# A change to a kernel

A Trainium2 kernel in raw Bass. Each change is traced through the code before it is run; then its result is given, and at the end why.

## The inputs

The reference program's inputs, by name, type and shape:

~~~text
L0_attn_x: float32 [16, 256, 128]
L0_attn_W_qkv: float32 [3072, 128]
L0_attn_b_qkv: float32 [3072]
L0_attn_W_o: float32 [128, 1024]
L0_attn_b_o: float32 [128]
L0_ffn_w_gate: int32 [384, 128]
L0_ffn_w_up: int32 [384, 128]
L0_ffn_w_down: int32 [128, 384]
L1_attn_W_qkv: float32 [128, 384]
L1_attn_b_qkv: float32 [384]
L1_attn_W_out: float32 [128, 128]
L1_attn_b_out: float32 [128]
L1_ffn_w_gate: int32 [384, 128]
L1_ffn_w_up: int32 [384, 128]
L1_ffn_w_down: int32 [128, 384]
L2_attn_Wq: float32 [128, 128]
L2_attn_Wk: float32 [128, 128]
L2_attn_Wv: float32 [128, 128]
L2_ffn_router_w: float32 [128, 4]
L2_ffn_router_b: float32 [4]
L2_ffn_wq: float32 [4, 128, 128]
L2_ffn_bq: float32 [4, 128]
L2_ffn_wk: float32 [4, 128, 128]
L2_ffn_bk: float32 [4, 128]
L2_ffn_wv: float32 [4, 128, 128]
L2_ffn_bv: float32 [4, 128]
L2_ffn_wo: float32 [4, 128, 128]
L2_ffn_bo: float32 [4, 128]
L3_attn_qkv_w: float32 [128, 384]
L3_attn_qkv_b: float32 [384]
L3_attn_out_w: float32 [128, 128]
L3_attn_out_b: float32 [128]
L3_ffn_k0: bool [256, 512]
L3_ffn_k1: bool [512, 512]
L3_ffn_k2: bool [512, 128]
L3_ffn_s0: float32 []
L3_ffn_s1: float32 []
L3_ffn_s2: float32 []
~~~

## The kernel

This version passes the check below. Parts that the changes do not touch are left out, as marked.

~~~python
from contextlib import ExitStack
import numpy as np
import concourse.bass as bass
from concourse import mybir
F32 = mybir.dt.float32
BF16 = mybir.dt.bfloat16
I32 = mybir.dt.int32
U8 = mybir.dt.uint8
ALU = mybir.AluOpType
ACT = mybir.ActivationFunctionType
AX_X = mybir.AxisListType.X
P = 128
D = 128
BATCHES = 16
SEQ = 256
TILES = BATCHES * SEQ // P
GROUPS = 8
LN_EPS = 1e-5
HEADS = 16
HD = 8
SLOT = 32
# ... lines 22 to 27 left out
EXPERTS = 4
# ... lines 29 to 32 left out
FREQS = D // 2 + 1
HIDDEN = 384
HCH = HIDDEN // P
FF3 = 512
NEG = -1e30
class Plan:
    def __init__(self, jobs, weights, unroll, first, rounds, drain, misc_uses=()):
        self.jobs, self.weights, self.unroll, self.first = jobs, weights, unroll, first
        self.rounds, self.drain, self.misc_uses = rounds, drain, misc_uses
# ... lines 42 to 52 stand in the diff
        self.ctx = ctx
def stage(nc, ctx, name):
    held = []
    def sem(n):
        held.append(ctx.enter_context(nc.semaphore(f"{name}_{n}")))
        return held[-1]
    def sb(n, shape, dt=F32):
        return ctx.enter_context(nc.sbuf_tensor(f"{name}_{n}", shape, dt))
# ... lines 61 to 63 left out
            def _(sp):
                for h in held:
                    sp.sem_clear(h)
# ... lines 67 to 76 left out
def batch_stats(dve, m, b):
    for t in range(2):
        last = dve.bn_stats(m.stats2[:, b, t, :], m.x32[:, b, t, :])
    return last
def group_stats(dve, m, g):
    for k in range(4):
        last = dve.bn_stats(m.stats4[:, g, k, :], m.x4[:, g, k, :])
    return last
def layer_norm(nc, m, name, rms=False, add_to_x=False, first=False, meanwhile=None):
    with ExitStack() as ctx:
        sem, sb, begin = stage(nc, ctx, name)
        stats = m.stats
        small = sb("small", [P, 8, TILES])
        xn = sb("xn", [P, 2, 4, D])
        turned = [ctx.enter_context(nc.psum_tensor(f"{name}_turned{k}", [P, 512], F32)) for k in range(2)]
        by_group = lambda a: a.rearrange("p (g k) -> p g k", k=4)
        mean, dif, var, root, rstd, tmp, guarded, shift = (small[:, k, :] for k in range(8))
        stats_done, dve_step, guarded_ready, root_ready = sem("stats_done"), sem("dve_step"), sem("guarded_ready"), sem("root_ready")
        xn_ready, turned_ready, xT_written, x_added = sem("xn_ready"), sem("turned_ready"), sem("xT_written"), sem("x_added")
        block = begin()
# ... lines 97 to 99 left out
        def _(dve):
            if first:
                with dve.Fori(0, GROUPS // 2) as r:
                    for k in range(8):
                        last = dve.bn_stats(stats[:, :, :].rearrange("p (r k) c -> p r k c", k=8)[:, r, k, :],
# ... lines 105 to 108 left out
            def then_wait(ins):
                n[0] += 1
                ins.then_inc(dve_step, 1)
                dve.wait_ge(dve_step, n[0])
            even, odd = stats[:, :, 1], stats[:, :, 4]
            dve.tensor_tensor(dif, even, odd, ALU.subtract).then_inc(dve_step, 1)
            dve.tensor_tensor(mean, even, odd, ALU.add).then_inc(dve_step, 1)
            n[0] = 2
            dve.wait_ge(dve_step, 2)
            dve.tensor_tensor(tmp, dif, dif, ALU.mult).then_inc(dve_step, 1)
            n[0] = 3
            then_wait(dve.tensor_tensor(var, stats[:, :, 2], stats[:, :, 5], ALU.add))
            then_wait(dve.scalar_tensor_tensor(out=var, in0=tmp, scalar=float(D // 4), in1=var, op0=ALU.mult, op1=ALU.add))
            if rms:
                then_wait(dve.tensor_scalar(guarded, var, (1.0 + RMS_EPS) / D, RMS_EPS * LN_EPS, ALU.mult, ALU.add))
            else:
                then_wait(dve.tensor_scalar(guarded, var, 1.0 / D, LN_EPS, ALU.mult, ALU.add))
            dve.tensor_scalar(mean, mean, 0.5, None, ALU.mult).then_inc(guarded_ready, 1)
            dve.wait_ge(guarded_ready, 1)
            dve.wait_ge(root_ready, 1)
            then_wait(dve.reciprocal(rstd, root))
            then_wait(dve.tensor_tensor(tmp, rstd, rstd, ALU.mult))
            then_wait(dve.tensor_tensor(tmp, tmp, guarded, ALU.mult))
            then_wait(dve.tensor_scalar(tmp, tmp, -0.5, 1.5, ALU.mult, ALU.add))
            then_wait(dve.tensor_tensor(rstd, rstd, tmp, ALU.mult))
            def group(b, turns):
                g = b if turns is None else turns * 2 + (b + 2)
                if turns is not None:
                    dve.wait_ge(turned_ready, turns * 2 + (b + 1))
                    if add_to_x:
                        dve.wait_ge(x_added, turns * 2 + (b + 1))
                for k in range(4):
                    last = dve.tensor_scalar(xn[:, b, k, :], m.x4[:, g, k, :], by_group(mean)[:, g, k:k + 1], by_group(rstd)[:, g, k:k + 1],
                                             ALU.subtract, ALU.mult)
                last.then_inc(xn_ready, 1)
                if add_to_x:
                    dve.wait_ge(xn_ready, b + 1 if turns is None else turns * 2 + (b + 3))
                    dve.tensor_tensor(m.xg[:, g, :], m.xg[:, g, :], xn[:, b, :, :].rearrange("p k d -> p (k d)"), ALU.add).then_inc(x_added, 1)
            in_pairs(dve, group)
        @block.scalar
        def _(act):
            act.wait_ge(dve_step, 6)
            act.activation(root, guarded, ACT.Sqrt).then_inc(root_ready, 1)
            with act.Fori(0, GROUPS // 2) as r:
                for b in range(2):
                    act.wait_ge(turned_ready, r * 2 + (b + 1))
                    act.activation(m.xT8[:, r * 2 + b, :], turned[b][:, :], ACT.Copy).then_inc(xT_written, 1)
        @block.tensor
        def _(pe):
            def group(b, turns):
                pe.wait_ge(xn_ready, b + 1 if turns is None else turns * 2 + (b + 3))
                if turns is not None:
                    pe.wait_ge(xT_written, turns * 2 + (b + 1))
                for k in range(4):
# ... lines 163 to 168 stand in the diff
        self.turns = turns
        self.past = turns * plan.unroll if turns is not None else 0
    def has(self, off):
        return 0 <= self.at + off < self.plan.jobs
    def known(self, off, least=0):
        return self.at + off >= least
    def n(self, off, per=1, plus=0):
        return self.past * per + ((self.at + off) * per + plus)
    def parity(self, off):
        return (self.at + off) % 2
    def quarter(self, off):
        return (self.at + off) % 4
    def expert(self, off):
        return (self.at + off) % self.plan.weights
    def batch(self, off):
        b = (self.at + off) // self.plan.weights
        return b if self.turns is None else self.turns * (self.plan.unroll // self.plan.weights) + b
# ... lines 186 to 189 left out
        step = self.at + off - uses[mine][1]
# ... lines 191 to 194 left out
def wait_alone(engine, sem, value, passed):
    engine.wait_ge(sem, value)
    engine.sem_inc(passed, 1)
def pipeline(engine, plan, step):
    for at in range(-LEAD, plan.first):
        step(Step(plan, at, None))
    with engine.Fori(0, plan.rounds) as turns:
        for u in range(plan.unroll):
            step(Step(plan, plan.first + u, turns))
    for at in range(plan.first + plan.rounds * plan.unroll, plan.jobs + plan.drain):
        step(Step(plan, at, None))
def attention8(nc, m, name, w, weights=1, rotary=False, masked=False, clear_mask=False):
    jobs, unroll, first = BATCHES * weights, 4, 4
    plan = Plan(jobs, weights, unroll, first, rounds=(jobs - LEAD - first) // unroll, drain=2)
    plan.misc_uses = [("qk", 3)] + ([("qk2", 3)] if rotary else []) + [("o", -2), ("m", 0), ("y", -2), ("out", -2), ("v", 0)]
    with ExitStack() as ctx:
        sem, sb, begin = stage(nc, ctx, name)
# ... lines 212 to 214 left out
        turned = sb("turned", [P, 2, SEQ]) if rotary else None
# ... lines 216 to 228 left out
        psT = [ctx.enter_context(nc.psum_tensor(f"{name}_psT{k}", [P, 512], F32)) for k in range(2)]
        psO = [ctx.enter_context(nc.psum_tensor(f"{name}_psO{k}", [P, 512], F32)) for k in range(2)]
        shared = [ctx.enter_context(nc.psum_tensor(f"{name}_shared{k}", [P, 512], F32)) for k in range(2)]
        scratch = nc.dram_tensor(f"{name}_scratch", (2, 2, 6, P, SEQ), BF16, kind="Internal").ap()
        stats_done = sem("stats_done")
        ones_set, mask_cleared, tokens_ready = sem("ones_set"), sem("mask_cleared"), sem("tokens_ready")
        sp_passed, pool_passed = sem("sp_passed"), sem("pool_passed")
        misc_full = [sem("misc_full0"), sem("misc_full1")]
        misc_taken = [sem("misc_taken0"), sem("misc_taken1")]
        turned_ready, raw_ready, high_ready = sem("turned_ready"), sem("raw_ready"), sem("high_ready")
# ... lines 239 to 260 left out
        block = begin()
# ... lines 262 to 297 left out
            def step(s):
                if s.has(2):
                    stacks(s)
                if s.has(0):
                    max_rows(s)
                if s.has(3):
                    save(s)
# ... lines 305 to 527 left out
            def step(s):
                for u in range(HEADS):
                    if s.has(1):
                        maxima(s, u)
                    if u == 3 and s.has(-2):
                        normalise(s)
                    if u == 10 and s.has(-2):
                        add_output(s)
                    if u == 11 and s.has(-2) and s.expert(-2) == weights - 1:
                        output_stats(s)
                    if u == 13 and s.has(0):
                        write_values(s)
# ... lines 540 to 546 left out
            def turn(s):
                for which in range(2):
                    wait_taken_alone(pool, s, ("qk", "qk2")[which], 3, pool_passed)
                    pool.tensor_tensor(raw[:, which, :, :], raw[:, which, :, :], w.tables[:, which, :, :], ALU.mult).then_inc(turned_ready, 1)
                wait_alone(pool, turned_ready, s.n(3, 3, 2), pool_passed)
                if s.known(3, 1):
                    wait_alone(pool, rest_ready, s.n(3), pool_passed)
                pool.tensor_tensor(turned[:, :, :], raw[:, 0, :, :], raw[:, 1, :, :], ALU.add).then_inc(turned_ready, 1)
                wait_alone(pool, turned_ready, s.n(3, 3, 3), pool_passed)
# ... lines 556 to 589 left out
            def step(s):
                if s.has(0):
                    split_max(s)
                if s.has(3):
                    split(s)
                if s.has(4):
                    tokens(s)
            pipeline(pool, plan, step)
def attention64(nc, m, w):
    jobs = BATCHES * L0_PAIRS
    plan = Plan(jobs=jobs, weights=L0_PAIRS, unroll=L0_PAIRS, first=L0_PAIRS + 2,
                           rounds=BATCHES - 2, drain=2)
    with ExitStack() as ctx:
        sem, sb, begin = stage(nc, ctx, "a64")
# ... lines 604 to 613 left out
        pb = lambda n: ctx.enter_context(nc.psum_tensor(f"a64_{n}", [P, 512], F32))
# ... lines 615 to 621 left out
        out_step, pool_passed, stats_done = sem("out_step"), sem("pool_passed"), sem("stats_done")
        block = begin()
        @block.sync
        def _(sp):
            for dst, src in m.later_loads:
                sp.dma_start(dst, src).then_inc(m.rest_loaded, 16)
        @block.gpsimd
        def _(pool):
            def step(s):
                if s.has(2) and (s.at + 2) % L0_PAIRS == 0:
                    if s.known(2, 1):
                        wait_alone(pool, v_projected, s.n(2), pool_passed)
                    pool.tensor_copy(xcur[:, :], m.xT16[:, s.batch(2), :]).then_inc(tokens_ready, 1)
                if s.has(-1):
                    wait_alone(pool, rsum_ready, s.n(-1, 1, 1), pool_passed)
                    if s.known(-1, 2):
                        wait_alone(pool, pv_ready, s.n(-1, 1, -1), pool_passed)
                    pool.tensor_tensor(vr[:, s.parity(-1), :, :], v[:, s.parity(-1), :, :],
                                       rsum[:, s.parity(-1), :].unsqueeze(2).to_broadcast([P, 4, L0_HD]), ALU.mult).then_inc(vr_ready, 1)
            pipeline(pool, plan, step)
        @block.tensor
        def _(pe):
# ... lines 644 to 688 left out
            def project_out(s):
# ... lines 690 to 697 left out
                if p == L0_PAIRS - 1:
                    for t in range(2):
                        mm = pe.matmul(psX[:, t * D:(t + 1) * D], m.ones[:, :], w.bo[:, :], start=False, stop=True, skip_group_check=True)
                    mm.then_inc(out_done, 1)
            def step(s):
                if s.has(0):
                    scores(s)
                if s.has(1):
                    project(s)
                if s.has(-2):
                    project_out(s)
                if s.has(-1):
                    prob_values(s)
            pipeline(pe, plan, step)
        @block.scalar
        def _(act):
            def step(s):
# ... lines 715 to 724 left out
                if s.has(-1):
# ... lines 726 to 728 left out
                    act.activation(zT[:, s.parity(-1), :], psZ[:, 0:SEQ], ACT.Copy).then_inc(zT_ready, 1)
            pipeline(act, plan, step)
        @block.vector
        def _(dve):
            dve.wait_ge(m.l0_loaded, m.l0_loads)
            def step(s):
# ... lines 735 to 747 left out
                if s.has(0):
# ... lines 749 to 751 left out
                    dve.reciprocal(rsum[:, s.parity(0), :], sums[:, s.parity(0), :]).then_inc(rsum_ready, 1)
                if s.has(-2) and s.expert(-2) == L0_PAIRS - 1:
                    b = s.batch(-2)
                    dve.wait_ge(out_done, b + 1)
                    dve.tensor_tensor(m.x16[:, b, :], psX[:, 0:SEQ], m.x16[:, b, :], ALU.add).then_inc(x_updated, 1)
                    dve.wait_ge(x_updated, b + 1)
                    batch_stats(dve, m, b).then_inc(stats_done, 1)
            def take_kv(s):
# ... lines 760 to 763 left out
                dve.tensor_scalar(qT[:, c, :], psQ[:, 0:SEQ], w.bqk[:, p, 0:1], None, ALU.add).then_inc(q_ready, 1)
                dve.tensor_scalar(kT[:, c, :], psQ[:, SEQ:512], w.bqk[:, p, 1:2], None, ALU.add).then_inc(k_ready, 1)
# ... lines 766 to 768 left out
                dve.tensor_tensor(v[:, c, :, :].rearrange("p (h t) d -> p t h d", h=2),
                                  psV[:, 0:SEQ].rearrange("p (t h d) -> p t h d", t=2, h=2),
                                  w.bv[:, p * P:(p + 1) * P].rearrange("p (h d) -> p h d", h=2).unsqueeze(1).to_broadcast([P, 2, 2, L0_HD]),
                                  ALU.add).then_inc(v_ready, 1)
            pipeline(dve, plan, step)
def swiglu(nc, m, name, w):
    with ExitStack() as ctx:
# ... lines 776 to 800 stand in the diff
                        if s.known(-1, 2):
                            pe.wait_ge(x_updated, s.n(-1, 1, -1))
                        for t in range(4):
                            for k in range(HCH):
                                mm = pe.matmul(out[h][:, t * D:(t + 1) * D], hidden[:, h, k, t * P:(t + 1) * P], w.down[:, k, :],
                                               start=(k == 0), stop=(k == HCH - 1))
                        mm.then_inc(out_ready, 1)
# ... lines 808 to 832 stand in the diff
                        dve.tensor_tensor(m.xg[:, g, :], out[s.parity(-1)][:, :], m.xg[:, g, :], ALU.add).then_inc(x_updated, 1)
                    if c == 2 and s.has(-1):
                        dve.wait_ge(x_updated, s.n(-1, 1, 1))
                        group_stats(dve, m, s.batch(-1)).then_inc(stats_done, 1)
            pipeline(dve, plan, step)
def sign_mlp(nc, m, w):
    CH = FF3 // P
    with ExitStack() as ctx:
        sem, sb, begin = stage(nc, ctx, "mlp")
# ... lines 842 to 859 stand in the diff
                            pe.wait_ge(x_ready, s.n(1, 1, 1))
                        if s.known(1, 1) or c >= 2:
                            pe.wait_ge(whole0_ready, s.n(1, CH, c - 1))
                        for part in range(3):
                            mm = pe.matmul(banks0[c % 2][:, :], w.k0[:, c * P:(c + 1) * P], xp[:, s.parity(1), part, :],
                                           start=(part == 0), stop=(part == 2))
                        mm.then_inc(p0, 1)
                    if c == 2 and s.has(-1):
# ... lines 868 to 870 left out
                        for t in range(4):
                            for k in range(CH):
                                mm = pe.matmul(out[s.parity(-1)][:, t * D:(t + 1) * D], h1[:, s.parity(-1), k, t * P:(t + 1) * P], w.k2[:, k, :],
                                               start=(k == 0), stop=(k == CH - 1))
                        mm.then_inc(out_ready, 1)
                    if s.has(0):
# ... lines 877 to 880 left out
                        for k in range(CH):
                            for part in range(3):
                                mm = pe.matmul(banks1[c % 2][:, :], w.k1[:, k, c * P:(c + 1) * P], h0p[s.parity(0)][:, k, part, :],
                                               start=(k == 0 and part == 0), stop=(k == CH - 1 and part == 2))
                        mm.then_inc(p1, 1)
# ... lines 886 to 897 stand in the diff
                            act.wait_ge(p1, s.n(1, CH, -CH))
                        if s.known(1, 1) or c >= 2:
                            act.wait_ge(h0_ready, s.n(1, CH, c - 1))
                        act.activation(h0p[s.parity(1)][:, c, 0, :], banks0[c % 2][:, :], ACT.Relu, scale=w.s[:, 0:1])
                        act.activation(whole0[:, c % 2, :], banks0[c % 2][:, :], ACT.Relu, scale=w.s[:, 0:1]).then_inc(whole0_ready, 1)
# ... lines 903 to 919 stand in the diff
                        g = s.batch(-1)
                        dve.wait_ge(out_ready, s.n(-1, 1, 1))
                        dve.scalar_tensor_tensor(out=m.xg[:, g, :], in0=out[s.parity(-1)][:, :], scalar=w.s[:, 2:3], in1=m.xg[:, g, :],
                                                 op0=ALU.mult, op1=ALU.add).then_inc(x_updated, 1)
                    if s.has(1):
                        dve.wait_ge(whole0_ready, s.n(1, CH, c + 1))
# ... lines 926 to 932 stand in the diff
                            dve.wait_ge(out_ready, s.n(0, 1, -1))
                        dve.tensor_scalar(h1[:, s.parity(0), c, :], banks1[c % 2][:, :], w.s[:, 1:2], 0.0, ALU.mult, ALU.max).then_inc(h1_ready, 1)
                    if s.has(1):
                        dve.wait_ge(middle0, s.n(1, CH, c + 1))
                        dve.tensor_tensor(h0p[s.parity(1)][:, c, 2, :], whole0[:, c % 2, :], h0p[s.parity(1)][:, c, 1, :],
# ... lines 938 to 944 stand in the diff
    with ExitStack() as ctx:
        sem, sb, begin = stage(nc, ctx, "fft")
        xcur = sb("xcur", [P, 2, SEQ])
        kqv = sb("kqv", [P, 2, 2, 3 * F2])
        square = sb("square", [P, 2, 2 * F2])
# ... lines 950 to 960 left out
        pb = lambda n: ctx.enter_context(nc.psum_tensor(f"fft_{n}", [P, 512], F32))
        psP, psQ, psC, psX = [pb("psP0"), pb("psP1")], pb("psQ"), pb("psC"), pb("psX")
        tokens_ready, projected, kqv_ready, dve_step, power_ready, size_ready = (
            sem("tokens_ready"), sem("projected"), sem("kqv_ready"), sem("dve_step"), sem("power_ready"), sem("size_ready"))
# ... lines 965 to 967 left out
        pool_passed, across_ready, stats_done = sem("pool_passed"), sem("across_ready"), sem("stats_done")
        block = begin()
        plan = Plan(jobs=BATCHES, weights=1, unroll=2, first=3, rounds=(BATCHES - 6) // 2, drain=0)
# ... lines 971 to 974 left out
        def _(pool):
            def step(s):
                if s.has(3):
                    if s.known(3, 2):
                        wait_alone(pool, projected, s.n(1, 1, 1), pool_passed)
                    pool.tensor_copy(xcur[:, s.parity(3), :], m.xT16[:, s.batch(3), :]).then_inc(tokens_ready, 1)
            pipeline(pool, plan, step)
        @block.tensor
        def _(pe):
            def step(s):
                if s.has(0):
# ... lines 986 to 989 left out
                    for i in range(2):
# ... lines 991 to 993 left out
                        mm = pe.matmul(o[:, P:SEQ], kv[:, a, 1, f], m.upto[:, 0:P], start=False, stop=True, skip_group_check=True)
                    mm.then_inc(total_ready, 1)
                if s.has(2):
# ... lines 997 to 1000 left out
                    for t in range(2):
                        mm = pe.matmul(psP[t][:, 0:3 * F2], xcur[:, c, t * P:(t + 1) * P], w.kqv[:, :], start=True, stop=True)
                    mm.then_inc(projected, 1)
                if s.has(0):
# ... lines 1005 to 1007 left out
                    for t in range(2):
                        for i in range(2):
                            mm = pe.matmul(psX[:, t * D:(t + 1) * D], final[:, i, t * P:(t + 1) * P], w.back[:, i, :], start=(i == 0), stop=(i == 1))
                    mm.then_inc(out_ready, 1)
                if s.has(1):
# ... lines 1013 to 1016 left out
                    for i in range(2):
                        for t in range(2):
                            mm = pe.transpose(psQ[0:FREQS, i * SEQ + t * P:i * SEQ + (t + 1) * P],
# ... lines 1020 to 1099 left out
def router(nc, m, w):
    with ExitStack() as ctx:
        sem, sb, begin = stage(nc, ctx, "router")
# ... lines 1103 to 1114 left out
        psT = ctx.enter_context(nc.psum_tensor("router_psT", [P, 512], F32))
        logits_ready, logitsT_ready, turned, step_done, top_ready, exp_ready, member_ready, counted, mask_ready, mask_turned, maskT_ready, saved = (
            sem(n) for n in ("logits_ready", "logitsT_ready", "turned", "step_done", "top_ready", "exp_ready", "member_ready",
                             "counted", "mask_ready", "mask_turned", "maskT_ready", "saved"))
        block = begin()
        @block.tensor
        def _(pe):
            for g in range(GROUPS):
                if g >= 2:
                    pe.wait_ge(logitsT_ready, g - 1)
                pe.matmul(psL[g % 2][0:EXPERTS, :], w.router[:, :], m.xT8[:, g, :], start=True, stop=True).then_inc(logits_ready, 1)
            pe.wait_ge(logitsT_ready, GROUPS)
            for t in range(TILES):
                mm = pe.transpose(psT[:, EXPERTS * t:EXPERTS * (t + 1)], logitsT[:, t * P:(t + 1) * P], m.identity[0:EXPERTS, 0:EXPERTS])
            mm.then_inc(turned, 1)
            pe.wait_ge(member_ready, 1)
            pe.matmul(psL[0][:, 0:P], m.ones[:, :], member[:, :, :].rearrange("p t e -> p (t e)"), start=True, stop=True).then_inc(counted, 1)
            pe.wait_ge(mask_ready, 1)
            pe.transpose(psL[1][:, 0:P], mask[:, :, :, :].rearrange("p t b e -> p (t b e)"), m.identity[:, :]).then_inc(mask_turned, 1)
        @block.scalar
        def _(act):
            for g in range(GROUPS):
                act.wait_ge(logits_ready, g + 1)
                act.activation(logitsT[:, g * 512:(g + 1) * 512], psL[g % 2][0:EXPERTS, :], ACT.Identity, bias=w.router_b[:, 0:1]).then_inc(logitsT_ready, 1)
            act.wait_ge(top_ready, 1)
            act.activation(prob[:, :, :], lg[:, :, :], ACT.Exp).then_inc(exp_ready, 1)
            act.wait_ge(mask_turned, 1)
            act.activation(maskT[:, :], psL[1][:, 0:P], ACT.Copy).then_inc(maskT_ready, 1)
        @block.sync
        def _(sp):
            sp.wait_ge(maskT_ready, 1)
            for t in range(2):
                rows = slice(t * BATCHES * EXPERTS, (t + 1) * BATCHES * EXPERTS)
                sp.dma_start(m.mask_dram.rearrange("b e k -> (b e) k")[:, t * P:(t + 1) * P], maskT[rows, :]).then_inc(saved, 16)
            sp.wait_ge(saved, 32)
        @block.vector
        def _(dve):
# ... lines 1152 to 1172 left out
            for e in range(EXPERTS):
                last = dve.tensor_tensor(rank[:, :, e], compare[:, 3 * e, :], compare[:, 3 * e + 1, :], ALU.add)
            chain(last)
            for e in range(EXPERTS):
                last = dve.tensor_tensor(rank[:, :, e], rank[:, :, e], compare[:, 3 * e + 2, :], ALU.add)
# ... lines 1178 to 1183 left out
            for t in range(2):
                last = dve.tensor_tensor(anyone[:, :, t, :], counts[:, :, 0, :], counts[:, :, 1, :], ALU.add)
# ... lines 1186 to 1193 left out
    def _(pool):
        pool.memset(m.ones_bf[:, :], 1.0).then_inc(ones_ready, 1)
        pool.memset(m.stackq[:, :, :, :], 0.0).then_inc(stacks_zero, 1)
        pool.memset(m.stackk[:, :, :, :], 0.0).then_inc(stacks_zero, 1)
    @block.sync
    def _(sp):
        sp.wait_ge(ones_ready, 1)
        sp.wait_ge(stacks_zero, 2)
        rows = []
        for r in (0, GROUP_ROWS):
            rows += [m.stackq[r + MASK_ROW:r + MASK_ROW + 1, :, :, :], m.stackk[r + MAX_ROW:r + MAX_ROW + 1, :, :, :],
                     m.stackk[r + MAX_ROW + 1:r + MAX_ROW + 2, :, :, :]]
        for row in rows:
            sp.dma_start(row, m.ones_bf[:, 0:4 * PAIRS * SEQ // P]).then_inc(rows_set, 16)
        sp.wait_ge(rows_set, 16 * len(rows))
def load(nc, m, a):
    W = Weights
    ctx = m.ctx
    sb = lambda n, s, dt=F32: ctx.enter_context(nc.sbuf_tensor(n, s, dt))
    x = sb("x", [P, TILES, D])
    m.x4 = x[:, :, :].rearrange("p (g k) d -> p g k d", k=4)
# ... lines 1215 to 1218 left out
    m.xT8 = xT[:, :].rearrange("p (g n) -> p g n", n=512)
    m.xT16 = xT[:, :].rearrange("p (b n) -> p b n", n=SEQ)
    m.identity, m.identity_bf, m.ones = sb("identity", [P, P]), sb("identity_bf", [P, P], BF16), sb("ones", [P, P])
    m.causal, m.upto = sb("causal", [P, P], BF16), sb("upto", [P, SEQ])
    m.stats = sb("stats", [P, TILES, 6])
    m.stats4 = m.stats[:, :, :].rearrange("p (g k) c -> p g k c", k=4)
    m.stats2 = m.stats[:, :, :].rearrange("p (b t) c -> p b t c", t=2)
    m.gate = sb("gate", [P, BATCHES, 2, EXPERTS])
# ... lines 1227 to 1231 left out
    def held(name, shape, src, dt=F32):
# ... lines 1233 to 1236 left out
    def row_matrix(name, shape, src):
        t = sb(name, shape)
        rows.append(t)
        row_loads.append((t[0:1, :, :] if len(shape) == 3 else t[0:1, :], src))
        return t
    rows, row_loads = [], []
    bcast = lambda ap, n: ap.unsqueeze(0).to_broadcast([P, n])
    l0 = W(wq=held("l0_wq", [P, 1024], a["l0_w"][:, 0]), wk=held("l0_wk", [P, 1024], a["l0_w"][:, 1]), wv=held("l0_wv", [P, 1024], a["l0_w"][:, 2]),
           bqk=held("l0_bqk", [P, L0_PAIRS, 3], a["l0_bqk"]), bv=held("l0_bv", [P, 1024], bcast(a["l0_bv"], 1024)),
           wo=held("l0_wo", [P, L0_PAIRS, D], a["l0_wo"]), bo=row_matrix("l0_bo", [P, D], a["l0_bo"].unsqueeze(0)))
# ... lines 1247 to 1256 stand in the diff
                    wv=held(f"{name}_wv", [P, weights, D], a[f"{name}_wv"]), wo=held(f"{name}_wo", [P, weights, D], a[f"{name}_wo"]),
                    bv=held(f"{name}_bv", [P, weights, D], a[f"{name}_bv"].unsqueeze(0).to_broadcast([P, weights, D])),
                    bo=row_matrix(f"{name}_bo", [P, weights, D], a[f"{name}_bo"].unsqueeze(0)),
                    bo_parts=sb(f"{name}_bo_parts", [P, 3, weights, D], BF16))
    l1 = W(**heads8("l1", 1), bq=held("l1_bq", [P, 1], a["l1_bq"]), bk=held("l1_bk", [P, 1], a["l1_bk"]), exp_scale=1.0, ones_value=float(np.sqrt(np.float32(D))))
    l2 = W(**heads8("l2", EXPERTS), bq=held("l2_bq", [P, EXPERTS], a["l2_bq"]), bk=held("l2_bk", [P, EXPERTS], a["l2_bk"]), exp_scale=0.5, ones_value=1.0,
           router=held("l2_router", [P, EXPERTS], a["router_w"]), router_b=held("l2_router_b", [EXPERTS, 1], a["router_b"].unsqueeze(1)))
    l3 = W(**heads8("l3", 1), wq2=held("l3_wq2", [P, 1, D], a["l3_wq2"]), wk2=held("l3_wk2", [P, 1, D], a["l3_wk2"]),
# ... lines 1265 to 1270 left out
    mlp = W(k0=sb("k0", [P, FF3], BF16), k1=sb("k1", [P, 4, FF3], BF16), k2=sb("k2", [P, 4, D]), s=sb("s", [P, 3]))
# ... lines 1272 to 1276 left out
    with ExitStack() as inner:
        sem, _, begin = stage(nc, inner, "load")
        x_loaded, zeroed, pool_step = sem("x_loaded"), sem("zeroed"), sem("pool_step")
        block = begin()
        @block.sync
        def _(sp):
            sp.dma_start(x[:, :, :], a["x"].rearrange("(t p) d -> p t d", p=P)).then_inc(x_loaded, 16)
            for dst, src in loads[:l0_loads]:
                sp.dma_start(dst, src).then_inc(m.l0_loaded, 16)
            sp.wait_ge(zeroed, 1)
            sp.dma_start(*row_loads[0]).then_inc(m.l0_loaded, 16)
            sp.wait_ge(x_loaded, 16)
        @block.vector
        def _(dve):
            for t in rows:
                last = dve.memset(t[:, :, :] if len(t.shape) == 3 else t[:, :], 0.0)
            last.then_inc(zeroed, 1)
            dve.memset(m.values[:, :, :, :, :], 0.0)
        @block.gpsimd
        def _(pool):
            pool.memset(m.identity[:, :], 0.0)
            pool.memset(m.ones[:, :], 1.0)
            pool.memset(m.causal[:, :], 0.0)
            pool.memset(m.upto[:, :], 1.0).then_inc(pool_step, 1)
            pool.wait_ge(pool_step, 1)
            pool.affine_select(out=m.identity[:, :], in_=m.identity[:, :], compare_op=ALU.not_equal, fill=1.0, base=0,
                               pattern=[[-1, P]], channel_multiplier=1).then_inc(pool_step, 1)
            pool.affine_select(out=m.causal[:, :], in_=m.causal[:, :], compare_op=ALU.is_ge, fill=NEG, base=0,
                               pattern=[[1, P]], channel_multiplier=-1)
            pool.affine_select(out=m.upto[:, 0:P], in_=m.upto[:, 0:P], compare_op=ALU.is_ge, fill=0.0, base=0,
                               pattern=[[1, P]], channel_multiplier=-1).then_inc(pool_step, 1)
            pool.wait_ge(pool_step, 2)
            pool.tensor_copy(m.identity_bf[:, :], m.identity[:, :]).then_inc(pool_step, 1)
    def prepare():
        with ExitStack() as inner:
            sem, _, begin = stage(nc, inner, "prepare")
            made, folded, split_step = sem("made"), sem("folded"), sem("split_step")
            psF = inner.enter_context(nc.psum_tensor("prepare_psF", [P, 512], F32))
            block = begin()
            @block.tensor
            def _(pe):
                pe.wait_ge(m.rest_loaded, m.rest_loads)
                for i in range(3):
                    mm = pe.matmul(psF[:, i * 2 * FREQS:(i + 1) * 2 * FREQS], fold_in[:, i, :], dft[:, :], start=True, stop=True)
                mm.then_inc(folded, 1)
# ... lines 1322 to 1329 stand in the diff
                    if k < 2:
                        part.then_inc(split_step, 1)
                        dve.wait_ge(split_step, 2 * k + 1)
                        for w in (l1, l2, l3):
                            rest = dve.tensor_tensor(w.bo[:, :, :], w.bo[:, :, :], w.bo_parts[:, k, :, :], ALU.subtract)
                        rest.then_inc(split_step, 1)
                        dve.wait_ge(split_step, 2 * k + 2)
                dve.tensor_scalar(mlp.s[:, 0:2], s_in[:, 0:2], 2.0, None, ALU.mult)
                dve.tensor_copy(mlp.s[:, 2:3], s_in[:, 2:3])
                dve.tensor_tensor(mlp.k0[:, :], ku[0][:, 0, :], ku[0][:, 1, :], ALU.subtract).then_inc(made, 1)
                dve.tensor_scalar(mlp.k1[:, :, :], ku[1][:, :, :], 2.0, -1.0, ALU.mult, ALU.add)
                dve.tensor_scalar(mlp.k2[:, :, :], ku[2][:, :, :], 2.0, -1.0, ALU.mult, ALU.add)
                dve.wait_ge(made, 1)
                dve.tensor_scalar(mlp.k0[:, :], mlp.k0[:, :], 2.0, None, ALU.mult)
                dve.wait_ge(folded, 1)
                dve.tensor_copy(fa.kqv[:, :], psF[:, 0:6 * FREQS])
    m.prepare = prepare
    m.l0, m.ffn, m.l1, m.l2, m.l3, m.fa, m.mlp = l0, ffn, l1, l2, l3, fa, mlp
def network(nc, a, out):
    m = Model(ExitStack())
    with m.ctx:
        load(nc, m, a)
# ... lines 1352 to 1362 stand in the diff
        layer_norm(nc, m, "n5")
        router(nc, m, m.l2)
# ... lines 1365 to 1371 stand in the diff
            def _(sp):
                sp.dma_start(out.rearrange("(b t p) d -> p b t d", t=2, p=P), m.x32).then_inc(stored, 16)
                sp.wait_ge(stored, 16)
def constants():
    n, f = np.arange(D), np.arange(FREQS)
    angle = 2 * np.pi * ((n[:, None] * f[None, :]) % D) / D
    dft = np.concatenate([np.cos(angle), -np.sin(angle)], axis=1)
    dft[:, FREQS] = 0.0
    dft[:, 2 * FREQS - 1] = 0.0
    weight = np.where((f == 0) | (f == FREQS - 1), 1.0, 2.0)[:, None] / D
    idft = np.stack([weight * np.cos(angle.T), -weight * np.sin(angle.T)], axis=1)
# ... lines 1383 to 1385 left out
    turn = (np.arange(SEQ)[None, :] * np.round(freqs)[:, None])
    cos, sin = np.cos(turn), np.sin(turn)
    rot = np.stack([np.concatenate([cos, cos]), np.concatenate([-sin, sin])])
    scale = np.array([np.float32(HD ** -0.5), 1.0])
# ... lines 1390 to 1445 left out
~~~

## The check

Each version is built for the chip and then run in the instruction-level simulator with its race detector on. The run must end, and the outputs must be finite and agree with the reference within bounds. A version can fail by a data race, a semaphore race, a deadlock, NaN or inf, wrong values, a read of memory that it has not written, or a refusal by the build. The simulator fills memory that was never written with NaN and refuses most reads of bytes that still belong to an earlier tile.

## Change 1, to the kernel above

~~~diff
--- before.py
+++ after.py
@@ -42,11 +42,12 @@
 class Weights:
     def __init__(self, wq=None, wk=None, wv=None, wo=None, bq=None, bk=None, bqk=None, bv=None, bo=None, bo_parts=None, wq2=None, wk2=None,
                  rot_bias=None, tables=None, router=None, router_b=None, exp_scale=1.0, ones_value=1.0,
-                 gate=None, up=None, down=None, kqv=None, back=None, k0=None, k1=None, k2=None, s=None):
+                 gate=None, up=None, down=None, gate16=None, up16=None, unit=None, kqv=None, back=None, k0=None, k1=None, k2=None, s=None):
         self.wq, self.wk, self.wv, self.wo, self.bq, self.bk, self.bqk, self.bv, self.bo = wq, wk, wv, wo, bq, bk, bqk, bv, bo
         self.bo_parts, self.wq2, self.wk2, self.rot_bias, self.tables = bo_parts, wq2, wk2, rot_bias, tables
         self.router, self.router_b, self.exp_scale, self.ones_value = router, router_b, exp_scale, ones_value
         self.gate, self.up, self.down, self.kqv, self.back = gate, up, down, kqv, back
+        self.gate16, self.up16, self.unit = gate16, up16, unit
         self.k0, self.k1, self.k2, self.s = k0, k1, k2, s
 class Model:
     def __init__(self, ctx):
@@ -163,6 +164,53 @@
                     t = pe.transpose(turned[b][:, k * D:(k + 1) * D], xn[:, b, k, :], m.identity[:, :])
                 t.then_inc(turned_ready, 1)
             in_pairs(pe, group)
+class Norm:
+    def __init__(self, m, sem, sb):
+        small = sb("small", [P, 7, TILES])
+        self.m, self.xn = m, sb("xn", [P, 2, 4, D])
+        self.mean, self.dif, self.var, self.root, self.rstd, self.tmp, self.guarded = (small[:, k, :] for k in range(7))
+        self.dve_step, self.guarded_ready, self.root_ready = sem("dve_step"), sem("guarded_ready"), sem("root_ready")
+        self.factors_ready, self.xn_ready, self.turned_ready = sem("factors_ready"), sem("xn_ready"), sem("turned_ready")
+    def factors(self, dve):
+        stats, mean, dif, var, tmp, rstd = self.m.stats, self.mean, self.dif, self.var, self.tmp, self.rstd
+        even, odd = stats[:, :, 1], stats[:, :, 4]
+        dve.tensor_tensor(dif, even, odd, ALU.subtract)
+        dve.tensor_tensor(mean, even, odd, ALU.add).then_inc(self.dve_step, 1)
+        dve.wait_ge(self.dve_step, 1)
+        dve.tensor_tensor(tmp, dif, dif, ALU.mult)
+        dve.tensor_tensor(var, stats[:, :, 2], stats[:, :, 5], ALU.add).then_inc(self.dve_step, 1)
+        dve.wait_ge(self.dve_step, 2)
+        dve.scalar_tensor_tensor(out=var, in0=tmp, scalar=float(D // 4), in1=var, op0=ALU.mult, op1=ALU.add).then_inc(self.dve_step, 1)
+        dve.wait_ge(self.dve_step, 3)
+        dve.tensor_scalar(self.guarded, var, 1.0 / D, LN_EPS, ALU.mult, ALU.add).then_inc(self.guarded_ready, 1)
+        dve.tensor_scalar(mean, mean, 0.5, None, ALU.mult)
+        dve.wait_ge(self.guarded_ready, 1)
+        dve.wait_ge(self.root_ready, 1)
+        dve.reciprocal(rstd, self.root).then_inc(self.dve_step, 1)
+        dve.wait_ge(self.dve_step, 4)
+        dve.tensor_tensor(tmp, rstd, rstd, ALU.mult).then_inc(self.dve_step, 1)
+        dve.wait_ge(self.dve_step, 5)
+        dve.tensor_tensor(tmp, tmp, self.guarded, ALU.mult).then_inc(self.dve_step, 1)
+        dve.wait_ge(self.dve_step, 6)
+        dve.tensor_scalar(tmp, tmp, -0.5, 1.5, ALU.mult, ALU.add).then_inc(self.dve_step, 1)
+        dve.wait_ge(self.dve_step, 7)
+        dve.tensor_tensor(rstd, rstd, tmp, ALU.mult).then_inc(self.factors_ready, 1)
+    def take_root(self, act):
+        act.wait_ge(self.guarded_ready, 1)
+        act.activation(self.root, self.guarded, ACT.Sqrt).then_inc(self.root_ready, 1)
+    def normalise(self, pool, s, off, passed):
+        if s.known(off, 2):
+            wait_alone(pool, self.turned_ready, s.n(off, 1, -1), passed)
+        g, b = s.batch(off), s.parity(off)
+        for k in range(4):
+            last = pool.tensor_scalar(self.xn[:, b, k, :], self.m.x4[:, g, k, :], self.mean.rearrange("p (g k) -> p g k", k=4)[:, g, k:k + 1],
+                                      self.rstd.rearrange("p (g k) -> p g k", k=4)[:, g, k:k + 1], ALU.subtract, ALU.mult)
+        last.then_inc(self.xn_ready, 1)
+    def turn(self, pe, s, off, to):
+        pe.wait_ge(self.xn_ready, s.n(off, 1, 1))
+        for k in range(4):
+            t = pe.transpose(to[:, k * D:(k + 1) * D], self.xn[:, s.parity(off), k, :], self.m.identity[:, :])
+        t.then_inc(self.turned_ready, 1)
 class Step:
     def __init__(self, plan, at, turns):
         self.plan, self.at = plan, at
@@ -776,25 +824,39 @@
         sem, sb, begin = stage(nc, ctx, name)
         silu = sb("silu", [P, 2, 512])
         hidden = sb("hidden", [P, 2, HCH, 512])
+        xp = sb("xp", [P, 2, 3, 512], BF16)
+        xrest = sb("xrest", [P, 2, 512])
         pb = lambda n: ctx.enter_context(nc.psum_tensor(f"{name}_{n}", [P, 512], F32))
         gate, up, out = [pb("gate0"), pb("gate1")], [pb("up0"), pb("up1")], [pb("out0"), pb("out1")]
+        turned = [pb("turned0"), pb("turned1")]
         projected, silu_ready, hidden_ready, out_ready, x_updated = (
             sem("projected"), sem("silu_ready"), sem("hidden_ready"), sem("out_ready"), sem("x_updated"))
-        stats_done = sem("stats_done")
+        stats_done, pool_passed = sem("stats_done"), sem("pool_passed")
+        x_high, x_rested, x_middle, x_ready = sem("x_high"), sem("x_rested"), sem("x_middle"), sem("x_ready")
+        norm = Norm(m, sem, sb)
         block = begin()
-        plan = Plan(jobs=GROUPS, weights=1, unroll=2, first=2, rounds=(GROUPS - 3) // 2, drain=1)
+        plan = Plan(jobs=GROUPS, weights=1, unroll=2, first=2, rounds=(GROUPS - 5) // 2, drain=1)
         def bank(s, c):
             return (s.at * HCH + c) % 2
         @block.tensor
         def _(pe):
             def step(s):
+                if s.has(2):
+                    if s.known(2, 2):
+                        pe.wait_ge(x_rested, s.n(2, 1, -1))
+                    norm.turn(pe, s, 2, turned[s.parity(2)])
                 for c in range(HCH):
                     if s.has(0):
+                        if c == 0:
+                            pe.wait_ge(x_ready, s.n(0, 1, 1))
                         if s.known(0, 1) or c >= 2:
                             pe.wait_ge(hidden_ready, s.n(0, HCH, c - 1))
-                        b, g = bank(s, c), s.batch(0)
-                        pe.matmul(gate[b][:, :], w.gate[:, c * P:(c + 1) * P], m.xT8[:, g, :], start=True, stop=True)
-                        pe.matmul(up[b][:, :], w.up[:, c * P:(c + 1) * P], m.xT8[:, g, :], start=True, stop=True).then_inc(projected, 1)
+                        b = bank(s, c)
+                        for to, weights in ((gate[b], w.gate16), (up[b], w.up16)):
+                            for part in range(3):
+                                mm = pe.matmul(to[:, :], weights[:, c * P:(c + 1) * P], xp[:, s.parity(0), part, :],
+                                               start=(part == 0), stop=(part == 2))
+                        mm.then_inc(projected, 1)
                     if c == 0 and s.has(-1):
                         h = s.parity(-1)
                         pe.wait_ge(hidden_ready, s.n(-1, HCH, HCH))
@@ -808,25 +870,54 @@
             pipeline(pe, plan, step)
         @block.scalar
         def _(act):
-            def step(s):
+            norm.take_root(act)
+            def step(s):
+                if s.has(2):
+                    act.wait_ge(norm.turned_ready, s.n(2, 1, 1))
+                    if s.known(2, 2):
+                        act.wait_ge(projected, s.n(0, HCH))
+                    act.activation(xp[:, s.parity(2), 0, :], turned[s.parity(2)][:, :], ACT.Copy).then_inc(x_high, 1)
                 if s.has(0):
                     for c in range(HCH):
                         act.wait_ge(projected, s.n(0, HCH, c + 1))
                         if s.known(0, 1) or c >= 2:
                             act.wait_ge(hidden_ready, s.n(0, HCH, c - 1))
                         b = bank(s, c)
-                        act.activation(silu[:, b, :], gate[b][:, :], ACT.Silu).then_inc(silu_ready, 1)
+                        act.activation(silu[:, b, :], gate[b][:, :], ACT.Silu, scale=w.unit).then_inc(silu_ready, 1)
             pipeline(act, plan, step)
+        @block.gpsimd
+        def _(pool):
+            pool.wait_ge(norm.factors_ready, 1)
+            def step(s):
+                if s.has(3):
+                    norm.normalise(pool, s, 3, pool_passed)
+                if s.has(2):
+                    b = s.parity(2)
+                    wait_alone(pool, x_rested, s.n(2, 1, 1), pool_passed)
+                    if s.known(2, 2):
+                        wait_alone(pool, projected, s.n(0, HCH), pool_passed)
+                    pool.tensor_copy(xp[:, b, 1, :], xrest[:, b, :]).then_inc(x_middle, 1)
+                    wait_alone(pool, x_middle, s.n(2, 1, 1), pool_passed)
+                    pool.tensor_tensor(xp[:, b, 2, :], xrest[:, b, :], xp[:, b, 1, :], ALU.subtract).then_inc(x_ready, 1)
+            pipeline(pool, plan, step)
         @block.vector
         def _(dve):
+            norm.factors(dve)
             def step(s):
                 for c in range(HCH):
+                    if c == 0 and s.has(2):
+                        b = s.parity(2)
+                        dve.wait_ge(x_high, s.n(2, 1, 1))
+                        if s.known(2, 2):
+                            dve.wait_ge(x_ready, s.n(2, 1, -1))
+                        dve.tensor_tensor(xrest[:, b, :], turned[b][:, :], xp[:, b, 0, :], ALU.subtract).then_inc(x_rested, 1)
                     if s.has(0):
                         b = bank(s, c)
                         dve.wait_ge(silu_ready, s.n(0, HCH, c + 1))
                         if c == 0 and s.known(0, 2):
                             dve.wait_ge(out_ready, s.n(0, 1, -1))
-                        dve.tensor_tensor(hidden[:, s.parity(0), c, :], silu[:, b, :], up[b][:, :], ALU.mult).then_inc(hidden_ready, 1)
+                        dve.scalar_tensor_tensor(out=hidden[:, s.parity(0), c, :], in0=up[b][:, :], scalar=w.unit, in1=silu[:, b, :],
+                                                 op0=ALU.mult, op1=ALU.mult).then_inc(hidden_ready, 1)
                     if c == 1 and s.has(-1):
                         g = s.batch(-1)
                         dve.wait_ge(out_ready, s.n(-1, 1, 1))
@@ -842,18 +933,25 @@
         xp = sb("xp", [P, 2, 3, 512], BF16)
         h0p = [held[:, :, :, :].rearrange("p b h t -> p (b h t)")[:, 0:CH * 3 * 512].rearrange("p (k c n) -> p k c n", k=CH, c=3)
                for held in (m.stackq, m.stackk)]
+        xrest = sb("xrest", [P, 2, 512])
         whole0 = sb("whole0", [P, 2, 512])
         h1 = sb("h1", [P, 2, CH, 512])
         pb = lambda n: ctx.enter_context(nc.psum_tensor(f"mlp_{n}", [P, 512], F32))
         banks0, banks1, out = [pb("a0"), pb("a1")], [pb("b0"), pb("b1")], [pb("out0"), pb("out1")]
+        turned = [pb("turned0"), pb("turned1")]
         x_high, x_rested, x_middle, x_ready = sem("x_high"), sem("x_rested"), sem("x_middle"), sem("x_ready")
         p0, whole0_ready, rest0_ready, middle0, h0_ready = sem("p0"), sem("whole0_ready"), sem("rest0_ready"), sem("middle0"), sem("h0_ready")
         p1, h1_ready, out_ready, x_updated, pool_passed = sem("p1"), sem("h1_ready"), sem("out_ready"), sem("x_updated"), sem("pool_passed")
+        norm = Norm(m, sem, sb)
         block = begin()
-        plan = Plan(jobs=GROUPS, weights=1, unroll=2, first=2, rounds=(GROUPS - 4) // 2, drain=1)
+        plan = Plan(jobs=GROUPS, weights=1, unroll=2, first=2, rounds=(GROUPS - 5) // 2, drain=1)
         @block.tensor
         def _(pe):
             def step(s):
+                if s.has(2):
+                    if s.known(2, 2):
+                        pe.wait_ge(x_rested, s.n(2, 1, -1))
+                    norm.turn(pe, s, 2, turned[s.parity(2)])
                 for c in range(CH):
                     if s.has(1):
                         if c == 0:
@@ -886,12 +984,14 @@
             pipeline(pe, plan, step)
         @block.scalar
         def _(act):
+            norm.take_root(act)
             def step(s):
                 for c in range(CH):
                     if c == 0 and s.has(2):
+                        act.wait_ge(norm.turned_ready, s.n(2, 1, 1))
                         if s.known(2, 2):
                             act.wait_ge(p0, s.n(0, CH, CH))
-                        act.activation(xp[:, s.parity(2), 0, :], m.xT8[:, s.batch(2), :], ACT.Copy).then_inc(x_high, 1)
+                        act.activation(xp[:, s.parity(2), 0, :], turned[s.parity(2)][:, :], ACT.Copy).then_inc(x_high, 1)
                     if s.has(1):
                         act.wait_ge(p0, s.n(1, CH, c + 1))
                         if c == 0 and s.known(1, 2):
@@ -903,17 +1003,21 @@
             pipeline(act, plan, step)
         @block.gpsimd
         def _(pool):
-            def step(s):
+            pool.wait_ge(norm.factors_ready, 1)
+            def step(s):
+                if s.has(3):
+                    norm.normalise(pool, s, 3, pool_passed)
                 for c in range(CH):
                     if s.has(1):
                         wait_alone(pool, rest0_ready, s.n(1, CH, c + 1), pool_passed)
                         pool.tensor_copy(h0p[s.parity(1)][:, c, 1, :], whole0[:, c % 2, :]).then_inc(middle0, 1)
                     if c == 1 and s.has(2):
                         wait_alone(pool, x_rested, s.n(2, 1, 1), pool_passed)
-                        pool.tensor_copy(xp[:, s.parity(2), 1, :], m.xT8[:, s.batch(2), :]).then_inc(x_middle, 1)
+                        pool.tensor_copy(xp[:, s.parity(2), 1, :], xrest[:, s.parity(2), :]).then_inc(x_middle, 1)
             pipeline(pool, plan, step)
         @block.vector
         def _(dve):
+            norm.factors(dve)
             def step(s):
                 for c in range(CH):
                     if c == 3 and s.has(-1):
@@ -926,7 +1030,9 @@
                         dve.tensor_tensor(whole0[:, c % 2, :], whole0[:, c % 2, :], h0p[s.parity(1)][:, c, 0, :], ALU.subtract).then_inc(rest0_ready, 1)
                     if c == 1 and s.has(2):
                         dve.wait_ge(x_high, s.n(2, 1, 1))
-                        dve.tensor_tensor(m.xT8[:, s.batch(2), :], m.xT8[:, s.batch(2), :], xp[:, s.parity(2), 0, :], ALU.subtract).then_inc(x_rested, 1)
+                        if s.known(2, 2):
+                            dve.wait_ge(x_ready, s.n(2, 1, -1))
+                        dve.tensor_tensor(xrest[:, s.parity(2), :], turned[s.parity(2)][:, :], xp[:, s.parity(2), 0, :], ALU.subtract).then_inc(x_rested, 1)
                     if s.has(0):
                         dve.wait_ge(p1, s.n(0, CH, c + 1))
                         if c == 0 and s.known(0, 2):
@@ -938,7 +1044,7 @@
                                           ALU.subtract).then_inc(h0_ready, 1)
                     if c == 2 and s.has(2):
                         dve.wait_ge(x_middle, s.n(2, 1, 1))
-                        dve.tensor_tensor(xp[:, s.parity(2), 2, :], m.xT8[:, s.batch(2), :], xp[:, s.parity(2), 1, :], ALU.subtract).then_inc(x_ready, 1)
+                        dve.tensor_tensor(xp[:, s.parity(2), 2, :], xrest[:, s.parity(2), :], xp[:, s.parity(2), 1, :], ALU.subtract).then_inc(x_ready, 1)
             pipeline(dve, plan, step)
 def fourier_attention(nc, m, w):
     F2 = 2 * FREQS
@@ -1247,10 +1353,11 @@
     l0_loads = len(loads)
     ffn, ints = [], []
     for i in range(2):
-        f = W(gate=sb(f"f{i}_gate", [P, HIDDEN]), up=sb(f"f{i}_up", [P, HIDDEN]), down=sb(f"f{i}_down", [P, HCH, D]))
+        f = W(gate=sb(f"f{i}_gate", [P, HIDDEN]), up=sb(f"f{i}_up", [P, HIDDEN]), down=sb(f"f{i}_down", [P, HCH, D]),
+              gate16=sb(f"f{i}_gate16", [P, HIDDEN], BF16), up16=sb(f"f{i}_up16", [P, HIDDEN], BF16), unit=float(np.float32(1.0 / 127.0)))
         for n, t, shape in (("gate", f.gate, [P, HIDDEN]), ("up", f.up, [P, HIDDEN]), ("down", f.down, [P, HCH, D])):
             loads.append((t[:, :].bitcast(I32) if len(shape) == 2 else t[:, :, :].bitcast(I32), a[f"f{i}_{n}"]))
-            ints.append(t[:, :] if len(shape) == 2 else t[:, :, :])
+        ints += [(f.gate16[:, :], f.gate[:, :], 1.0), (f.up16[:, :], f.up[:, :], 1.0), (f.down[:, :, :], f.down[:, :, :], f.unit)]
         ffn.append(f)
     def heads8(name, weights):
         return dict(wq=held(f"{name}_wq", [P, weights, D], a[f"{name}_wq"]), wk=held(f"{name}_wk", [P, weights, D], a[f"{name}_wk"]),
@@ -1322,8 +1429,8 @@
             @block.vector
             def _(dve):
                 dve.wait_ge(m.rest_loaded, m.rest_loads)
-                for t in ints:
-                    dve.tensor_scalar(t, t.bitcast(I32), float(np.float32(1.0 / 127.0)), None, ALU.mult)
+                for to, whole, unit in ints:
+                    dve.tensor_scalar(to, whole.bitcast(I32), unit, None, ALU.mult)
                 for k in range(3):
                     for w in (l1, l2, l3):
                         part = dve.tensor_copy(w.bo_parts[:, k, :, :], w.bo[:, :, :])
@@ -1352,11 +1459,9 @@
         layer_norm(nc, m, "n0", rms=True, first=True, meanwhile=fill_stacks)
         attention64(nc, m, m.l0)
         m.prepare()
-        layer_norm(nc, m, "n1")
         swiglu(nc, m, "f0", m.ffn[0])
         layer_norm(nc, m, "n2")
         attention8(nc, m, "a1", m.l1)
-        layer_norm(nc, m, "n3")
         swiglu(nc, m, "f1", m.ffn[1])
         layer_norm(nc, m, "n4", add_to_x=True)
         fourier_attention(nc, m, m.fa)
@@ -1365,7 +1470,6 @@
         attention8(nc, m, "a2", m.l2, weights=EXPERTS, masked=True)
         layer_norm(nc, m, "n6")
         attention8(nc, m, "a3", m.l3, rotary=True, clear_mask=True)
-        layer_norm(nc, m, "n7")
         sign_mlp(nc, m, m.mlp)
         with nc.semaphore("stored") as stored, nc.Block() as block:
             @block.sync
~~~

### Trace

1. The hunks in order.
- `Weights`: new fields `gate16`, `up16`, `unit`.
- `Norm`: SBUF `small`, `xn` (two slots) and seven semaphores. VectorE makes the factors, ScalarE the root, GpSimd `xn`, TensorE the transposes.
- `swiglu`: SBUF `xp` (two slots, three bf16 parts), `xrest`; PSUM `turned` (two banks); semaphores `pool_passed`, `x_high`, `x_rested`, `x_middle`, `x_ready`; `rounds` from `(GROUPS-3)//2` to `(GROUPS-5)//2`; six bf16 matmuls per chunk; a new GpSimd block.
- `sign_mlp`: `xrest`, `turned`, `Norm`, `rounds` from `(GROUPS-4)//2` to `(GROUPS-5)//2`; `m.xT8` reads become `turned` and `xrest`.
- `load` and `prepare`: `gate16` and `up16` written as whole numbers, `down` scaled by `unit`.
- `network`: `layer_norm` n1, n3 and n7 removed.

2. Plan counts. With `GROUPS` = 8, `(8-5)//2` = 1 round of `at` = 2, 3, then `at` = 4 to 8. Inside the loop `has(3)` asks for jobs 5 and 6, both below 8. `first` is 2, and the prologue starts at `-LEAD`, whose line is left out; `attention8` uses `has(4)`. Bank parity `(s.at * HCH + c) % 2` is kept by a round of two jobs, since 6 is even. The counts agree.

3. PSUM. `swiglu` has gate, up, out and turned, two each: 8 banks of 2 KiB, exactly the eight per partition in the Trainium skill's "PSUM — Partial Sum Buffer". `sign_mlp` also has 8. Each `layer_norm` holds its banks in its own `ExitStack`. SBUF growth inside `swiglu` is about 27 KiB (`xn` 16, `xp` 6, `xrest` 4, `small` 0.9), with 3 KiB more persistent. The stage is left with about 43 KiB of its own; the persistent total cannot be formed.

4. `Norm.factors`. Does an unincremented write escape, such as `dif` or `mean * 0.5`? `dif` precedes `mean` on VectorE, and the wait for `dve_step` 1 follows; the skill's PSUM page calls the VectorE queue strict FIFO. `mean` at half precedes the `rstd` instruction that raises `factors_ready`. ScalarE writes `root` after `guarded_ready` 1, and `reciprocal` waits for `root_ready` 1. `stats` is read at the front, and VectorE waits for `dve_step` 2, which covers those reads, before `group_stats` rewrites it. These close.

5. `normalise` and `turn`. Job j = `at+3` waits for `turned_ready` >= j-1, so jobs 0 to j-2 have been transposed and the `xn` slot is free. For job 2 the value is 1, and job 0 is done. `turn` waits for `xn_ready` >= j+1 and, from job 2, for `x_rested` >= j-1. `x_rested` for a job follows VectorE's wait on `x_high`, so both readers of the `turned` bank are finished. `x4` of group `at+3` is read while VectorE adds into group `at-1`: disjoint.

6. `xrest` in `swiglu`. VectorE waits for `x_ready` >= `n(2,1,-1)` = j-1, and `x_ready` is raised by GpSimd's last reader of `xrest`. This closes.

7. Weights and operands. `gate16` and `up16` are written in `prepare`, which runs before `f0`. `unit` is a Python float, so it serves as an immediate for both `activation` and `scalar_tensor_tensor`. `scalar_tensor_tensor` has one PSUM tensor input, `up[b]`. In `swiglu` GpSimd touches only SBUF: `xn`, `x4`, `mean`, `rstd`, `xrest`, `xp`. No refusal appears here.

8. Slots of `xp` in `swiglu`. Who reads a slot? TensorE in step `at` reads `xp[:, s.parity(0), part, :]` for job `at`, in all three chunks. Who writes it? In the same step ScalarE writes `xp[:, s.parity(2), 0, :]` for job `at+2`. Parity of `at+2` equals parity of `at`, so it is the slot of the job being projected.

Is the write held until job `at` is projected? The line is `act.wait_ge(projected, s.n(0, HCH))`. `n(0, 3)` is 3·`at`, and `projected` rises once per chunk, so the value covers jobs 0 to `at-1` only. At `at` = 0 the wait is for 0. At `at` = 2 it is for 6, when job 2, chunks 7 to 9, has not been counted.

9. Does another wait order it? Before the write ScalarE also has `act.wait_ge(norm.turned_ready, s.n(2, 1, 1))`, which is 3 at `at` = 0. TensorE issues `norm.turn` for job 2 at the top of step 0, ahead of the projection of job 0, so that signal precedes the six matmuls of chunk 0. Transitively, `turned_ready` 3 needs `x_rested` 1, which says only that job 0 was split from the transpose. ScalarE's own earlier instructions are the root and `x_high` for jobs 0 and 1; its silu for job 0 comes after the write in the same step.

So at `at` = 0 ScalarE may write part 0 of slot 0 while TensorE reads it for chunks 0 and 1 of job 0. In the other direction, TensorE's c = 0 waits are `x_ready` >= 1 and no `hidden_ready`; nothing there waits for `x_high` 3. No chain orders the pair.

10. Chunk 2. TensorE waits for `hidden_ready` >= 1, which needs silu of chunk 0, which ScalarE issues after the overwriting write. So chunk 2 of job 0 is ordered after part 0 has become job 2's. Wrong data in chunk 2 is therefore certain on every schedule, alongside the unordered pair in chunks 0 and 1.

11. GpSimd does the same. `wait_alone(pool, projected, s.n(0, HCH), pool_passed)` is for 0 at `at` = 0, before it writes `xp[:, b, 1, :]` for job 2 into slot 0; its other wait, `x_rested` 3, follows `x_high` 3. The part 2 write follows likewise. Both are unordered with TensorE's reads for job 0.

12. `sign_mlp`, briefly. TensorE projects job `at+1`, and ScalarE waits for `p0` >= `n(0, CH, CH)`, which covers all of job `at`, so the slot is free there. `xrest` is guarded by `x_ready` >= j-1, and `x_middle` precedes it. The same lag in `swiglu` is one job shorter, because the projection there is `has(0)`.

13. Deadlock in `swiglu`. ScalarE at step `at` needs TensorE's turn of job `at+2`, issued first in step `at`, which needs `xn` from GpSimd's step `at-1`. GpSimd's waits there concern jobs already split or projected. No cycle is seen.

14. Weighing. The overwriting of `xp` in `swiglu` is met in the first full job of `f0`. The write and chunk 0's read have no order on any chain, so the detector should report it before any output is compared. The wrong values of chunk 2 are also certain but show only at the end. The forecast is a data race on `xp`.

Verdict before the run: it fails with a data race (chance of passing: 3 in 100).

### Result

The version failed with a data race.

~~~text
RaceCondition: Single-core race (core 0)
WRITE(f0_xp) without proper synchronization with prior op READ(f0_xp) which is PE instruction #2137, but this WRITE is only synchronized with PE instructions through #2127.
Prior Instruction I-2428 :  PE Matmult out=[dt.float32@f0_up1_set:[[512, 128], [1, 512]]] in=[dt.bfloat16@f0_xp_set:[[3072, 128], [1, 512]], dt.bfloat16@f0_up16_set+128:[[384, 128], [1, 128]]] start_tensor_calc=True stop_tensor_calc=False tile_size=(128, 128) tile_position=(0, 0) 
Current Instruction I-2749 : ACT Activation wait:S[f0_projected]>=0 out=[dt.bfloat16@f0_xp_set:[[3072, 128], [1, 512]]] in=[dt.float32@f0_turned0_set:[[512, 128], [1, 512]], 0, 1, 0] func=ActivationFunctionType.Copy  update:S[f0_x_high]++1
~~~

## Trying a fix

Steps 8 and 9 found this fault. The message is ScalarE's write with `S[f0_projected]>=0` against PE #2137, chunk 1's read (`f0_up16_set+128`), PE being covered only through #2127. A bare `s.n(0, HCH, HCH)` would deadlock, so ScalarE's copy and VectorE's subtraction move later; GpSimd's wait grows too.

~~~diff
--- before.py
+++ after.py
@@ -873,9 +873,4 @@
             norm.take_root(act)
             def step(s):
-                if s.has(2):
-                    act.wait_ge(norm.turned_ready, s.n(2, 1, 1))
-                    if s.known(2, 2):
-                        act.wait_ge(projected, s.n(0, HCH))
-                    act.activation(xp[:, s.parity(2), 0, :], turned[s.parity(2)][:, :], ACT.Copy).then_inc(x_high, 1)
                 if s.has(0):
                     for c in range(HCH):
@@ -885,4 +880,9 @@
                         b = bank(s, c)
                         act.activation(silu[:, b, :], gate[b][:, :], ACT.Silu, scale=w.unit).then_inc(silu_ready, 1)
+                if s.has(2):
+                    act.wait_ge(norm.turned_ready, s.n(2, 1, 1))
+                    if s.known(2, 2):
+                        act.wait_ge(projected, s.n(0, HCH, HCH))
+                    act.activation(xp[:, s.parity(2), 0, :], turned[s.parity(2)][:, :], ACT.Copy).then_inc(x_high, 1)
             pipeline(act, plan, step)
         @block.gpsimd
@@ -896,5 +896,5 @@
                     wait_alone(pool, x_rested, s.n(2, 1, 1), pool_passed)
                     if s.known(2, 2):
-                        wait_alone(pool, projected, s.n(0, HCH), pool_passed)
+                        wait_alone(pool, projected, s.n(0, HCH, HCH), pool_passed)
                     pool.tensor_copy(xp[:, b, 1, :], xrest[:, b, :]).then_inc(x_middle, 1)
                     wait_alone(pool, x_middle, s.n(2, 1, 1), pool_passed)
@@ -906,10 +906,4 @@
             def step(s):
                 for c in range(HCH):
-                    if c == 0 and s.has(2):
-                        b = s.parity(2)
-                        dve.wait_ge(x_high, s.n(2, 1, 1))
-                        if s.known(2, 2):
-                            dve.wait_ge(x_ready, s.n(2, 1, -1))
-                        dve.tensor_tensor(xrest[:, b, :], turned[b][:, :], xp[:, b, 0, :], ALU.subtract).then_inc(x_rested, 1)
                     if s.has(0):
                         b = bank(s, c)
@@ -919,4 +913,10 @@
                         dve.scalar_tensor_tensor(out=hidden[:, s.parity(0), c, :], in0=up[b][:, :], scalar=w.unit, in1=silu[:, b, :],
                                                  op0=ALU.mult, op1=ALU.mult).then_inc(hidden_ready, 1)
+                    if c == HCH - 1 and s.has(2):
+                        b = s.parity(2)
+                        dve.wait_ge(x_high, s.n(2, 1, 1))
+                        if s.known(2, 2):
+                            dve.wait_ge(x_ready, s.n(2, 1, -1))
+                        dve.tensor_tensor(xrest[:, b, :], turned[b][:, :], xp[:, b, 0, :], ALU.subtract).then_inc(x_rested, 1)
                     if c == 1 and s.has(-1):
                         g = s.batch(-1)
~~~

Both writers of `xp` now wait for 3·(`at`+1), which counts every read of job `at`. The new risk is a cycle. Job `at`'s silus and products now precede the copy and the subtraction on their queues, and TensorE's transpose of job `at+2` needs only `x_rested` >= `at`+1, raised two steps earlier, so none closes. Space is unchanged. A second fault in `sign_mlp` or in the values could still be hidden, but a pass is likely. Chance of passing: 86 in 100.

The patched version passed the check.

The run confirms the order: no race and no deadlock in the simulator; the patched version was not run on a chip. The patch cures the fault and gives up the overlap of splitting job `at+2` with the projection of job `at`. GpSimd's larger wait also follows through `x_rested`, so it was not tested alone. The forecast's "needs only `x_rested`" is false: `norm.turn` also waits for `xn_ready`, raised in GpSimd's step `at-1`.

## Why change 1 failed

A slot of two may be refilled for job `at+2` only after every read of job `at`; a wait on `projected` covers them at 3·(`at`+1). The rule comes from the code and the message; the Trainium skill's overview adds that engines synchronize only through semaphores. Before the change TensorE read `m.xT8`, written by `layer_norm` in an earlier block, and `swiglu` had no staged slots for the projection's input. A chip is harmed: chunk 2 of job 0 reads job 2's part 0 (not run).

The trace in hindsight. The forecast of the failure was right. Steps 8 and 9 decided it.

False in step 1: "seven semaphores"; `Norm` makes six. False in step 3: "about 27 KiB (`xn` 16": `xn` is 2·4·128 fp32, 4 KiB, so the growth is about 15 KiB, and "about 43 KiB of its own" is about 31 with `silu` 4 and `hidden` 12. The last sentence of step 12 has it backwards: staging leads the projection by two jobs in `swiglu` and by one in `sign_mlp`, so the lead is one job longer, and it is the wait's cover that falls one job short. None of these touched the verdict.

Step 10's wrong values and step 11's GpSimd write were not shown by a run of their own. The patched version orders both. It runs the same `Norm`, `unit` and `sign_mlp` lines, so the doubts of steps 4, 7 and 12 close in the simulator.

To carry over. When a producer stages jobs ahead into a two-slot buffer, take the job that last read the slot and check that the wait's count includes all of that job's reads, or that another wait orders the write after them: with two slots, staging two jobs ahead of the consumer's own step must come after the current job's reads, not only the previous one's.
